# A change to a kernel

A Trainium2 kernel in raw Bass for eight cores. Each change is traced through the code before it is run; then its result is given, and at the end why.

## The inputs

From the reference program:

~~~python
kernel_name = 'mk_prb_d1_jaxref_2048_7d9f79'
def setup_inputs(seed: int = 0):
    np.random.seed(seed)
    _w = jnp.asarray
    def _L0_attn_setup():
        import jax, jax.numpy as jnp
        import numpy as np
        C = 8.0
        B, S, D = (4, 4096, 2048)
        key = jax.random.key(seed)
        k1, k2, k3, k4 = jax.random.split(key, 4)
        x = jax.random.normal(k1, (B, S, D), dtype=jnp.float32)
        std = 1.0 / np.sqrt(D)
        Wa = jax.random.normal(k2, (D, D), dtype=jnp.float32) * std
        Wx = jax.random.normal(k3, (D, D), dtype=jnp.float32) * std
        ba = jnp.zeros((D,), dtype=jnp.float32)
        bx = jnp.zeros((D,), dtype=jnp.float32)
        u = jax.random.uniform(k4, (D,), minval=0.9, maxval=0.999, dtype=jnp.float32)
        Lam = -jnp.log(u ** (-1.0 / C) - 1.0)
        return {'x': x, 'Wa': Wa, 'Wx': Wx, 'ba': ba, 'bx': bx, 'Lam': Lam}
    _L0_attn_in = _L0_attn_setup()
    def _L0_ffn_setup():
        import jax, jax.numpy as jnp
        import numpy as np
        RANK = 64
        SCALING = 1.0 / RANK
        TEMPERATURE = 1.0
        key = jax.random.key(seed)
        k_x, k_a, k_b, k_w = jax.random.split(key, 4)
        B_, S, D = (4, 2048, 2048)
        E, R, O = (8, RANK, 2048)
        x = jax.random.normal(k_x, (B_, S, D), dtype=jnp.float32)
        A = jax.random.normal(k_a, (E, R, D), dtype=jnp.float32) * (1.0 / np.sqrt(D))
        Bw = jax.random.normal(k_b, (E, O, R), dtype=jnp.float32) * 0.02
        Wr = jax.random.normal(k_w, (E, D), dtype=jnp.float32) * (1.0 / np.sqrt(D))
        br = jnp.zeros((E,), dtype=jnp.float32)
        return {'x': x, 'A': A, 'B': Bw, 'Wr': Wr, 'br': br}
    _L0_ffn_in = _L0_ffn_setup()
    _d = {
        "L0_attn_x": _L0_attn_in["x"],
        "L0_attn_Wa": _L0_attn_in["Wa"],
        "L0_attn_Wx": _L0_attn_in["Wx"],
        "L0_attn_ba": _L0_attn_in["ba"],
        "L0_attn_bx": _L0_attn_in["bx"],
        "L0_attn_Lam": _L0_attn_in["Lam"],
        "L0_ffn_A": _L0_ffn_in["A"],
        "L0_ffn_B": _L0_ffn_in["B"],
        "L0_ffn_Wr": _L0_ffn_in["Wr"],
        "L0_ffn_br": _L0_ffn_in["br"],
    }
    _x0 = _d["L0_attn_x"]
    _d["L0_attn_x"] = jax.random.normal(jax.random.fold_in(jax.random.key(seed), 1), (8, 2048, 2048), dtype=_x0.dtype)
    del _x0
    return _d
~~~

## The kernel

This version passes the check below. Parts that the changes do not touch are left out, as marked.

~~~python
import numpy as np
from contextlib import ExitStack
import concourse.bass as bass
import concourse.mybir as mybir
from concourse.bass_utils import run_bass_kernel_spmd
F32 = mybir.dt.float32
BF16 = mybir.dt.bfloat16
F16 = mybir.dt.float16
AF = mybir.ActivationFunctionType
ALU = mybir.AluOpType
AX = mybir.AxisListType.X
S = 2048
D = 2048
ER = 512
EPS = 1e-5
XS = 128.0
NC = 2
NR = 5
LA = 4
# ... lines 20 to 27 left out
class Queue:
# ... lines 29 to 32 left out
    def need(self, toks):
        for t in toks:
# ... lines 35 to 40 left out
            if self.met.get(id(sem), 0) < v:
                self.met[id(sem)] = v
                self.items.append(("wait", sem.h, v))
    def op(self, name, *args, after=(), inc=True, **kw):
        self.need(after)
        if inc:
            tok = self.sem.bump(1)
            self.items.append(("op", name, args, kw, self.sem.h, 1))
            return tok
        self.items.append(("op", name, args, kw, None, 0))
        return None
    def dma(self, out, in_, sem, after=()):
        self.need(after)
        tok = sem.bump(16)
        self.items.append(("dma", out, in_, sem.h))
        return tok
# ... lines 57 to 61 left out
            "stt": lambda: e.scalar_tensor_tensor,
            "scan": lambda: e.tensor_tensor_scan,
            "copy": lambda: e.tensor_copy, "memset": lambda: e.memset,
# ... lines 65 to 79 left out
def build_nc():
    nc = bass.Bass("TRN2", target_bir_lowering=False)
    def din(name, shape, dt=F32):
        return nc.dram_tensor(name, shape, dt, kind="ExternalInput").ap()
# ... lines 84 to 92 left out
    brb_d = din("brb", [128, 32])
    id_d = din("ident", [128, 128])
    on_d = din("ones", [128, 128])
    sel_d = din("selr", [128, 8])
    out = nc.dram_tensor("out", [D, S], F32, kind="ExternalOutput").ap()
    ad = nc.dram_tensor("ad", [16, 128, 1024], BF16, kind="Internal").ap()
    xnd = nc.dram_tensor("xnd", [D, 1024], F32, kind="Internal").ap()
    hgd = nc.dram_tensor("hgd", [2, 4, 128, 2048], BF16, kind="Internal").ap()
    top = ExitStack()
    def newsem(name):
        return Sem(top.enter_context(nc.semaphore(name)))
    def sb(name, shape, dt=F32):
        return top.enter_context(nc.sbuf_tensor(name, shape, dt))
    ident = sb("identf", [128, 128])
    ones = sb("onesf", [128, 128])
    selr = sb("selrf", [128, 8])
    brb = sb("brbf", [128, 32])
    ba = sb("ba_s", [128, 16])
    bx = sb("bx_s", [128, 16])
    lam = sb("lam_s", [128, 16])
    cng = sb("cng", [128, 16])
    epsb = sb("epsb", [128, 1])
    wrhl = sb("wrhl", [128, 512], BF16)
    car = sb("car", [128, 16])
    st6 = sb("st6", [128, 24])
    mv = [sb(f"mv{c}", [128, 16]) for c in range(NC)]
    sd = sb("sd", [128, 8])
# ... lines 120 to 137 stand in the diff
    btb = sb("btb", [128, 2048], BF16)
    wf = [sb(f"wf{j}", [128, 1024]) for j in range(6)]
    ch = [sb(f"ch{j}", [128, 512]) for j in range(19)]
    aux = [sb(f"aux{j}", [128, 512]) for j in range(2)]
    bank = [top.enter_context(nc.psum_tensor(f"pb{j}", [128, 512], F32))
            for j in range(8)]
    PE = Queue(newsem("q_pe"))
    ACT = Queue(newsem("q_act"))
    DVE = Queue(newsem("q_dve"))
    POOL = Queue(newsem("q_pool"))
    SP = Queue(newsem("q_sp"))
    def xc(j, kt, lo=False):
        t = xl[j] if lo else xh[j]
        return t[:, kt * 512:kt * 512 + 512]
    def ks(kt):
        return slice(kt * 128, kt * 128 + 128)
    def tcols(c, tb):
        return slice(c * 1024 + tb * 512, c * 1024 + tb * 512 + 512)
# ... lines 156 to 161 stand in the diff
    s_ar = [newsem(f"s_ar{j}") for j in range(16)]
    s_ad = [newsem(f"s_ad{j}") for j in range(16)]
    s_nd = [newsem(f"s_nd{j}") for j in range(2)]
    s_out = [newsem(f"s_out{j}") for j in range(4)]
    s_rg = [newsem(f"s_rg{j}") for j in range(NR)]
    s_aux = [newsem(f"s_aux{j}") for j in range(2)]
    s_stg = [newsem(f"s_stg{j}") for j in range(2)]
    x_ok = [[None] * 8 for _ in range(7)]
    x_free = [None] * 7
    row_free = [[None] * 8 for _ in range(7)]
    hg_ok = {}
    wf_free = [[] for _ in range(6)]
    ring_free = [[] for _ in range(NR)]
    ch_free = [[] for _ in range(19)]
# ... lines 176 to 199 stand in the diff
        if j == 0:
            w.append(st_hist.get("aggr"))
        t = DVE.op("bn_stats", st6[:, 6 * j:6 * j + 6], buf, after=w)
        if j == 3:
            st_hist["aggr"] = DVE.op("bn_aggr", mv[c][:, 2 * i:2 * i + 2],
                                     st6[:], after=[t])
            st_hist[(c, i)] = st_hist["aggr"]
# ... lines 207 to 213 stand in the diff
        for i in range(4):
            k = 8 * tb + 2 * i
            DVE.op("tensor_scalar", BCM[:, ks(i)], ident[:], mv[c][:, k:k + 1],
                   None, ALU.mult, after=w)
            r = DVE.op("tensor_scalar", BCR[:, ks(i)], ident[:], rs[:, i:i + 1],
                       XS, ALU.mult, ALU.mult, after=[r])
        st_hist["dg"] = r
        return r
    def bcast(dg):
# ... lines 223 to 229 left out
        bank_free[4], bank_free[5] = [m], [r]
        return [m, r]
    wh = [half(wf[j // 2], j % 2) for j in range(12)]
    XB = wh[:8]
    xb_free = {j: [] for j in range(8)}
    xb_idle = list(range(8))
    def xb_next():
        b = xb_idle.pop(0)
        return b, XB[b]
# ... lines 239 to 249 stand in the diff
    tmp_ok = [None] * 8
# ... lines 251 to 284 stand in the diff
    tr_done = {}
    def xn_tile(tb, i, hf):
        t = (xh if i < 2 else xl)[XN[tb][hf]]
# ... lines 288 to 306 stand in the diff
                   rsx[:, i:i + 1], ALU.mult, ALU.mult, after=[r])
# ... lines 308 to 331 stand in the diff
        b, B12 = xb_next()
        t = ACT.op("activation", B12, bank[0][:], AF.Copy, after=[p1, xb_free[b]])
        bank_free[0] = [t]
        f1, f2 = combos(kt, B12, t, bank[2][:], p2)
        xb_give(b, f1)
        bank_free[2] = f2
    nd_ok = {}
    x1_ld, x2_ld = {}, {}
    def xn_load(tb, kt):
        b, v = xb_next()
        ld = SP.dma(v, xnd[ks(kt), tb * 512:tb * 512 + 512], s_wh[b],
                    after=[xb_free[b], nd_ok[tb, kt]])
        return b, v, ld
# ... lines 345 to 351 stand in the diff
        (b1, B12, l1), (b2, B22, l2) = x2_ld[kt]
        f1, f2 = combos(kt, B12, l1, B22, l2)
        xb_give(b1, f1)
        xb_give(b2, f2)
    KORD = [k for i in range(8) for k in (i, i + 8)]
    HB = (4, 5, 6, 7)
    RB = 3
    AST = (0, 1, 2)
    rg = [half(r[:].bitcast(F32), j) for r in ring for j in range(2)]
    btf = btb[:].bitcast(F32)
    AR = [x.bitcast(BF16) for x in
          rg[0:4] + wh[8:12] + [half(btf, 0), half(btf, 1)] + rg[4:10]]
    a_ld, a_ok, a_done, ad_ok = {}, {}, {}, {}
    ar_free = [[] for _ in range(16)]
    def a_load(n):
        f = AST[n % 3]
        kt = KORD[n]
# ... lines 369 to 378 stand in the diff
    def a_again(n):
        a_ok[n] = [SP.dma(AR[n], ad[n], s_ar[n], after=[ad_ok[n], ar_free[n]])]
    h_mov = []
    h_done = {}
    def h_step(c, tb, n):
        kt = KORD[n]
        if n == 0:
            h_mov.clear()
        hi, lo = half(AR[n], 0), half(AR[n], 1)
# ... lines 388 to 395 left out
        for e in range(4):
            for i, (w, m) in enumerate(((hi, mh), (hi, ml), (lo, mh))):
                p = PE.op("matmul", bank[HB[e]][:], w[:, ks(e)], m,
# ... lines 399 to 402 left out
                          inc=(i == 2 and (e == 3 or n == 15)))
# ... lines 404 to 406 left out
        ar_free[n] = [p] + ([ad_ok[n]] if c == 0 else [])
        if n % 4 == 3:
            for i in range(2):
                for g in range(4):
                    k, m0, m1 = h_mov[n - 3 + g]
                    r = PE.op("matmul", bank[RB][32 * g:32 * g + 32, :],
                              wrhl[:, k * 32:k * 32 + 32], m1 if i else m0,
# ... lines 414 to 502 stand in the diff
        y = u % 2 == 1
        ITEMS.append((u, "P6"))
        ITEMS += [(u, "H0")] if y else []
        ITEMS.append((u, "P5"))
        ITEMS += [(u, "H1")] if y else []
        ITEMS.append((u, "P7"))
        ITEMS += [(u, "H2")] if y else []
# ... lines 510 to 515 left out
    NP = len(ITEMS)
# ... lines 517 to 522 left out
    def gate_phase(c, background):
        slot_n[0] = 0
        roles = {0: {"A11": 4, "A12": 5, "A21": 0, "A22": 1, "S1": 2, "S2": 3}}
# ... lines 526 to 529 left out
        ld, made, idle, split_tok, slot, prod, post = {}, {}, {}, {}, {}, {}, {}
# ... lines 531 to 537 left out
        def combine(q):
            if q >= NP:
                return
            u, name = ITEMS[q]
            r = roles[u]
            if name == "P6":
                t = DVE.op("tensor_tensor", wf[r["S1"]][:], wf[r["A21"]][:],
                           wf[r["A22"]][:], ALU.add,
                           after=[ld[u, "A21"], ld[u, "A22"],
                                  idle.get((u, "S1")), wf_free[r["S1"]]])
                made[u, "S1"] = t
                made[u, "S2"] = DVE.op("tensor_tensor", wf[r["S2"]][:],
                                       wf[r["S1"]][:], wf[r["A11"]][:],
                                       ALU.subtract,
                                       after=[t, ld[u, "A11"],
                                              idle.get((u, "S2")),
                                              wf_free[r["S2"]]])
                wf_free[r["S1"]] = wf_free[r["S2"]] = []
            if name == "P7":
                made[u, "S3"] = DVE.op("tensor_tensor", wf[r["A21"]][:],
                                       wf[r["A11"]][:], wf[r["A21"]][:],
                                       ALU.subtract, after=[made[u, "S1"]])
            if name == "P3":
                made[u, "S4"] = DVE.op("tensor_tensor", wf[r["A12"]][:],
# ... lines 562 to 572 stand in the diff
            if name[0] == "H":
                kb = int(name[1])
                hg_ld[u, kb] = SP.dma(ring[s][:], hgd[c, kb], s_rg[s],
# ... lines 576 to 591 stand in the diff
                if name == "P4":
                    for x in range(6):
                        wf_free[x] = [h, p, made[u, "S4"]] + split_tok[u, "P3"]
                return
            if name == "P5":
                load(n, "A11", [h, p])
            if name == "P7":
                load(n, "A12", [made[u, "S3"], made[u, "S2"], split_tok[u, "P1"]])
                load(n, "A21", [h, p])
            if name == "P3":
                load(n, "A22", [made[u, "S4"], split_tok[u, "P6"]])
# ... lines 603 to 608 stand in the diff
            hi, lo = ring[s][:, 0:1024], ring[s][:, 1024:2048]
            if name[0] == "H":
                kb = int(name[1])
                for o in range(2):
                    bh = btb[:, o * 1024 + kb * 128:o * 1024 + kb * 128 + 128]
                    bl = btb[:, o * 1024 + 512 + kb * 128:
                             o * 1024 + 512 + kb * 128 + 128]
                    for tb in range(2):
                        b = YBK[2 * o + tb]
                        mh, ml = half(hi, tb), half(lo, tb)
                        for i, (wt, m) in enumerate(((bh, mh), (bh, ml), (bl, mh))):
                            p = PE.op("matmul", bank[b][:], wt, m,
# ... lines 621 to 625 left out
                                      inc=(i == 2 and (kb == 3 or (o == 1 and tb == 1))))
# ... lines 627 to 674 left out
        a_t, s_t, sx_t, i_t, r_t, h_t, u_t, y_ok, bt_ok = (
            {}, {}, {}, {}, {}, {}, {}, {}, {})
# ... lines 677 to 746 left out
        def after_product(q):
# ... lines 748 to 756 left out
            if not isx:
# ... lines 758 to 780 left out
                elif name == "P3":
                    t = add_out(u, "P3", S2B, AB[1])
                    a_t[1] = sig(AB[1], ch[AB[1]][:], ba, h1, t)
                elif name == "P4":
                    t = sig(AB[2], bank[u % 2][:], ba, h2, prod[u, "P4"])
                    bank_free[u % 2] = [t]
                    a_t[2] = t
                    for blk, ht in ((0, h1), (3, h2), (1, h1), (2, h2)):
# ... lines 789 to 795 stand in the diff
                i_add = add_out(u, "P2", S1B, IB[0])
                for blk in range(4):
                    s_t[blk] = ACT.op("activation", ch[SB[blk]][:],
                                      ch[AB[blk]][:], AF.Square,
                                      after=[a_t[blk], ch_free[SB[blk]]])
                    ch_free[SB[blk]] = []
                i_t[0] = i_add
            elif name == "P6":
                for blk in range(4):
# ... lines 805 to 808 left out
                    s_t[blk] = ACT.op("activation", ch[SB[blk]][:],
                                      ch[SB[blk]][:], AF.Sqrt, scale=-1.0,
                                      bias=1.0, after=[s_t[blk]])
# ... lines 812 to 842 left out
                    stores()
                    scan(hp, 3)
                    finish(hp, 3)
                    stores()
        done = [0]
# ... lines 848 to 921 stand in the diff
                load(0, "A22", None)
            h_step(c, 1, n)
            if n == 8:
# ... lines 925 to 964 stand in the diff
    loaded = []
    aux_at = [0, 0]
    bc = {"tb": 0, "stage": 0, "tok": None, "last": []}
    def later_tokens(t, wa):
        while loaded and loaded[0][2] <= t - 2:
            task, b, _, ld = loaded.pop(0)
            if task[0] == "st":
# ... lines 972 to 985 left out
        tb = bc["tb"]
# ... lines 987 to 995 left out
        for b in range(2):
# ... lines 997 to 999 left out
            if bc["stage"] == 2 and norms[tb]:
                _, kt = norms[tb].pop(0)
                ld = SP.dma(aux[b][:], xT[ks(kt), tcols(1, tb)], s_aux[b],
                            after=[aux_free[b]])
                loaded.append((("nm", tb, kt), b, t, ld))
            elif todo:
# ... lines 1006 to 1008 left out
                ld = SP.dma(aux[b][:], xin[row:row + 128,
                                           (n % 4) * 512:(n % 4) * 512 + 512],
                            s_aux[b], after=[aux_free[b]])
                loaded.append((task, b, t, ld))
    tails = {}
    bgt = [0]
# ... lines 1015 to 1021 stand in the diff
            if name == "P7":
                for j in range(8):
                    xb_free[j] = list(wf_free[j // 2])
                for n in range(8):
# ... lines 1026 to 1031 stand in the diff
                for n in (4, 5, 6, 7):
                    ar_free[n] = list(wf_free[4 + (n - 4) // 2])
# ... lines 1034 to 1056 stand in the diff
        for q in range(NP):
            step(q)
    for p in range(6):
# ... lines 1060 to 1083 stand in the diff
    for i in range(2):
        SP.need([(s_stg[i], s_stg[i].n)])
    for i in range(16):
        POOL.need([(s_ad[i], s_ad[i].n)])
    for i in range(2):
        POOL.need([(s_nd[i], s_nd[i].n)])
# ... lines 1090 to 1116 left out
    lam = np.asarray(inputs["L0_attn_Lam"], f32)
# ... lines 1118 to 1123 left out
    selr = np.zeros((128, 8), f32)
# ... lines 1125 to 1136 left out
        "brb": np.ascontiguousarray(np.tile(br.reshape(1, 8), (128, 4))),
# ... lines 1138 to 1152 left out
~~~

## The check

Each version is built for the chip and then run in the instruction-level simulator with its race detector on. The run must end, and the outputs must be finite and agree with the reference within bounds. A version can fail by a data race, a semaphore race, a deadlock, NaN or inf, wrong values, a read of memory that it has not written, or a refusal by the build. The simulator fills memory that was never written with NaN and refuses most reads of bytes that still belong to an earlier tile.

## Change 1, to the kernel above

~~~diff
--- before.py
+++ after.py
@@ -120,18 +120,18 @@
     rs = sb("rs", [128, 8])
     rsx = sb("rsx", [128, 8])
     nbx = sb("nbx", [128, 8])
-    g_lt = sb("g_lt", [128, 32])
-    g_ls = sb("g_ls", [128, 32])
-    g_ex = sb("g_ex", [128, 32])
-    g_pr = sb("g_pr", [128, 32])
-    g_pm = sb("g_pm", [128, 32])
-    g_c1 = sb("g_c1", [128, 32])
-    g_c2 = sb("g_c2", [128, 32])
-    g_g = sb("g_g", [128, 32])
-    g_mx = sb("g_mx", [128, 4])
-    g_sm = sb("g_sm", [128, 4])
-    g_rc = sb("g_rc", [128, 4])
-    g_tm = sb("g_tm", [128, 4])
+    g_lt = sb("g_lt", [128, 64])
+    g_ls = sb("g_ls", [128, 64])
+    g_ex = sb("g_ex", [128, 64])
+    g_pr = sb("g_pr", [128, 64])
+    g_pm = sb("g_pm", [128, 64])
+    g_c1 = sb("g_c1", [128, 64])
+    g_c2 = sb("g_c2", [128, 64])
+    g_g = sb("g_g", [128, 64])
+    g_mx = sb("g_mx", [128, 8])
+    g_sm = sb("g_sm", [128, 8])
+    g_rc = sb("g_rc", [128, 8])
+    g_tm = sb("g_tm", [128, 8])
     xh = [sb(f"xh{j}", [128, 4096], F16) for j in range(7)]
     xl = [sb(f"xl{j}", [128, 4096], F16) for j in range(7)]
     ring = [sb(f"ring{j}", [128, 2048], BF16) for j in range(NR)]
@@ -156,6 +156,7 @@
     def half(t, j):
         return t[:, j * 512:j * 512 + 512]
     s_cst = newsem("s_cst")
+    s_id = newsem("s_id")
     s_wf = [newsem(f"s_wf{j}") for j in range(6)]
     s_wh = [newsem(f"s_wh{j}") for j in range(12)]
     s_ch = [newsem(f"s_ch{j}") for j in range(18)]
@@ -176,24 +177,30 @@
     aux_free = [[], []]
     bank_free = [[] for _ in range(8)]
     btb_free = []
-    for t, d in ((ident, id_d), (ones, on_d), (selr, sel_d), (brb, brb_d),
+    id_ok = SP.dma(ident[:], id_d, s_id)
+    eps_ok = DVE.op("memset", epsb[:], EPS)
+    z = DVE.op("memset", wrhl[:], 0.0)
+    sq0 = ACT.op("activation", sd[:, 0:1], epsb[:], AF.Sqrt, after=[eps_ok])
+    for t, d in ((ones, on_d), (selr, sel_d), (brb, brb_d),
                  (ba, ba_d), (bx, bx_d), (lam, lam_d)):
         cst = ACT.dma(t[:], d, s_cst)
     wrf = ch[17]
     wr_ld = ACT.dma(wrf[:, 0:128], wr_d, s_ch[17])
-    eps_ok = DVE.op("memset", epsb[:], EPS)
-    e1 = ACT.op("activation", cng[:], lam[:], AF.Exp, scale=-1.0, after=[cst])
-    e2 = ACT.op("activation", lam[:], cng[:], AF.Ln, bias=1.0, after=[e1])
-    cng_ok = ACT.op("activation", cng[:], lam[:], AF.Copy, scale=-8.0, after=[e2])
-    z = DVE.op("memset", wrhl[:], 0.0)
     def wr_view(o):
         return bass.AP(wrhl, o, [[512, 128], [32, 16], [1, 8]])
-    wr_src = bass.AP(wrf, 0, [[512, 128], [8, 16], [1, 8]])
-    wr1 = ACT.op("activation", wr_view(0), wr_src, AF.Copy, after=[wr_ld, z])
-    wr_ok = DVE.op("tensor_tensor", wr_view(8), wr_src, wr_view(0),
-                   ALU.subtract, after=[wr_ld, wr1])
-    ch_free[17] = [wr_ok]
-    sq0 = ACT.op("activation", sd[:, 0:1], epsb[:], AF.Sqrt, after=[eps_ok])
+    late = {}
+    def router_weights():
+        src = bass.AP(wrf, 0, [[512, 128], [8, 16], [1, 8]])
+        t = ACT.op("activation", wr_view(0), src, AF.Copy, after=[wr_ld, z])
+        p = DVE.op("tensor_tensor", wr_view(8), src, wr_view(0), ALU.subtract,
+                   after=[wr_ld, t])
+        ch_free[17] = [p]
+        late["wr"] = [t, p]
+    def decay_rates():
+        t = ACT.op("activation", cng[:], lam[:], AF.Exp, scale=-1.0, after=[cst])
+        t = ACT.op("activation", lam[:], cng[:], AF.Ln, bias=1.0, after=[t])
+        late["cng"] = ACT.op("activation", cng[:], lam[:], AF.Copy, scale=-8.0,
+                             after=[t])
     st_hist = {}
     def stat_sum(c, i, j, buf, ld):
         w = [ld]
@@ -207,7 +214,7 @@
         return t
     BCM, BCR = ch[7], ch[18]
     def bcast_diag(c, tb, free):
-        w = [st_hist[(c, 4 * tb + 3)], st_hist.get("dg"), cst, free]
+        w = [st_hist[(c, 4 * tb + 3)], st_hist.get("dg"), id_ok, free]
         var = bass.AP(mv[c], 8 * tb + 1, [[16, 128], [2, 4]])
         t = ACT.op("activation", sd[:, 0:4], var, AF.Sqrt, bias=epsb[:], after=w)
         r = DVE.op("reciprocal", rs[:, 0:4], sd[:, 0:4], after=[t])
@@ -239,11 +246,12 @@
     def xb_give(b, toks):
         xb_free[b] = list(toks)
         xb_idle.append(b)
-    def split(src, ready, j, kt):
-        w = [ready, x_free[j], row_free[j][kt]]
-        t = ACT.op("activation", xc(j, kt), src, AF.Copy, after=w)
+    def cast(src, ready, j, kt):
+        return ACT.op("activation", xc(j, kt), src, AF.Copy,
+                      after=[ready, x_free[j], row_free[j][kt]])
+    def residue(src, t, j, kt):
         p = DVE.op("tensor_tensor", xc(j, kt, True), src, xc(j, kt),
-                   ALU.subtract, after=w + [t])
+                   ALU.subtract, after=[t, x_free[j], row_free[j][kt]])
         x_ok[j][kt] = [t, p]
         return [t, p]
     TMP = (3, 4, 5, 6, 7, 8, 9, 10)
@@ -251,34 +259,44 @@
     chx = [t[:].bitcast(F16) for t in ch]
     def tmp_view(kt, lo):
         return half(chx[TMP[kt]], 1 if lo else 0)
+    owed = []
+    def pay():
+        while owed:
+            owed.pop(0)()
     def combos(kt, B12, n1, B22, n2):
         w = [n1, ch_free[TMP[kt]]]
-        t = ACT.op("activation", tmp_view(kt, False), B12, AF.Copy, after=w)
-        d12 = DVE.op("tensor_tensor", tmp_view(kt, True), B12,
-                     tmp_view(kt, False), ALU.subtract, after=w + [t])
-        tmp_ok[kt] = [t, d12]
-        s22 = split(B22, n2, 6, kt)
+        c12 = ACT.op("activation", tmp_view(kt, False), B12, AF.Copy, after=w)
+        c22 = cast(B22, n2, 6, kt)
         b3, T1 = xb_next()
         q = DVE.op("tensor_tensor", T1, B12, xc(0, kt), ALU.subtract,
                    after=[n1, xb_free[b3], x_ok[0][kt]])
         q = DVE.op("tensor_tensor", T1, T1, xc(0, kt, True), ALU.subtract, after=[q])
+        pay()
+        cT1 = cast(T1, q, 5, kt)
+        d12 = DVE.op("tensor_tensor", tmp_view(kt, True), B12,
+                     tmp_view(kt, False), ALU.subtract, after=w + [c12])
+        tmp_ok[kt] = [c12, d12]
+        s22 = residue(B22, c22, 6, kt)
         b4, T3 = xb_next()
         q3 = DVE.op("tensor_tensor", T3, B22, B12, ALU.subtract,
                     after=[n1, n2, xb_free[b4]])
-        sT1 = split(T1, q, 5, kt)
+        cT3 = cast(T3, q3, 2, kt)
         b5, T2 = xb_next()
         q2 = DVE.op("tensor_tensor", T2, B22, T1, ALU.subtract,
                     after=[n2, q, xb_free[b5]])
-        xb_give(b4, split(T3, q3, 2, kt))
-        xb_give(b3, sT1 + [q2])
+        cT2 = cast(T2, q2, 1, kt)
+        xb_give(b3, residue(T1, cT1, 5, kt) + [q2])
+        xb_give(b4, residue(T3, cT3, 2, kt))
         b6, X3 = xb_next()
         q4 = DVE.op("tensor_tensor", X3, xc(4, kt), T2, ALU.subtract,
                     after=[q2, xb_free[b6], x_ok[4][kt]])
         q5 = DVE.op("tensor_tensor", X3, X3, xc(4, kt, True), ALU.add, after=[q4])
-        xb_give(b5, split(T2, q2, 1, kt) + [q4])
-        xb_give(b6, split(X3, q5, 3, kt))
-        return [t, d12, q3], s22 + [q2, q3]
+        cX3 = cast(X3, q5, 3, kt)
+        xb_give(b5, residue(T2, cT2, 1, kt) + [q4])
+        owed.append(lambda: xb_give(b6, residue(X3, cX3, 3, kt)))
+        return [c12, d12, q3], s22 + [q2, q3]
     XN = {0: (2, 5), 1: (1, 3)}
+    LF = (0, 1, 2, 3, 4, 5, 0, 1, 2, 3, 0, 1, 2, 3, 0, 1)
     land_free = [[] for _ in range(6)]
     land = {}
     xn_ok = {}
@@ -288,19 +306,21 @@
         return bass.AP(t, 0, [[4096, 128], [1, 4096]]).bitcast(F32).rearrange(
             "p (k c) -> p k c", k=8)[:, :, (i % 2) * 128:(i % 2) * 128 + 128]
     def land_load(p):
-        f = p % 6
+        f = LF[p]
         row = (p // 2) * 128
         land[p] = SP.dma(wf[f][:], xin[row:row + 128,
                                        (p % 2) * 1024:(p % 2) * 1024 + 1024],
                          s_wf[f], after=[land_free[f]])
-    def norm_tile(i):
+    def tile_sums(i):
         for j in range(4):
             p = 2 * i + j // 2
-            a = stat_sum(0, i, j, half(wf[p % 6], j % 2), land[p])
-        a = st_hist[(0, i)]
-        t = ACT.op("activation", sd[:, i:i + 1], mv[0][:, 2 * i + 1:2 * i + 2],
-                   AF.Sqrt, bias=epsb[:], after=[a, sq0])
-        r = DVE.op("reciprocal", rs[:, i:i + 1], sd[:, i:i + 1], after=[t])
+            stat_sum(0, i, j, half(wf[LF[p]], j % 2), land[p])
+        late["sd", i] = ACT.op("activation", sd[:, i:i + 1],
+                               mv[0][:, 2 * i + 1:2 * i + 2], AF.Sqrt,
+                               bias=epsb[:], after=[st_hist[(0, i)], sq0])
+    def norm_tile(i):
+        r = DVE.op("reciprocal", rs[:, i:i + 1], sd[:, i:i + 1],
+                   after=[late["sd", i]])
         r = DVE.op("tensor_scalar", rsx[:, i:i + 1], rs[:, i:i + 1], XS, None,
                    ALU.mult, after=[r])
         r = DVE.op("stt", nbx[:, i:i + 1], mv[0][:, 2 * i:2 * i + 1], -1.0,
@@ -308,24 +328,29 @@
         for h in range(2):
             p = 2 * i + h
             t = ACT.op("activation", xn_tile(i // 4, i % 4, h),
-                       wf[p % 6][:].rearrange("p (k c) -> p k c", k=8),
+                       wf[LF[p]][:].rearrange("p (k c) -> p k c", k=8),
                        AF.Identity, scale=rsx[:, i:i + 1], bias=nbx[:, i:i + 1],
                        after=[r])
-            land_free[p % 6] = [t]
-        xn_ok[i // 4, i % 4] = t
+            land_free[LF[p]] = [t]
+            xn_ok[i // 4, i % 4, h] = t
     def transposed(tb, kt, b):
         for i in range(4):
             p = PE.op("matmul", bank[b][:, ks(i)],
                       xn_tile(tb, i, kt // 8)[:, kt % 8, :], ident[:],
                       start=True, stop=True, skip_group_check=True,
-                      after=[cst, xn_ok[tb, i], bank_free[b]], inc=(i == 3))
+                      after=[id_ok, xn_ok[tb, i, kt // 8], bank_free[b]], inc=(i == 3))
         row_free[XN[tb][kt // 8]][kt % 8] = p
         return p
+    first_cast = {}
     def x_first0(n):
         kt = KORD[n]
         b = n % 3
         p = transposed(0, kt, b)
-        bank_free[b] = split(bank[b][:], p, 0 if kt < 8 else 4, kt % 8)
+        first_cast[n] = cast(bank[b][:], p, 0 if kt < 8 else 4, kt % 8)
+    def x_first0_lo(n):
+        kt = KORD[n]
+        bank_free[n % 3] = residue(bank[n % 3][:], first_cast[n],
+                                   0 if kt < 8 else 4, kt % 8)
     def x_second0(kt):
         p1 = transposed(1, kt, 0)
         p2 = transposed(1, kt + 8, 2)
@@ -345,7 +370,11 @@
     def x_first1(n):
         kt = KORD[n]
         b, v, ld = x1_ld[n]
-        xb_give(b, split(v, ld, 0 if kt < 8 else 4, kt % 8))
+        first_cast[n] = cast(v, ld, 0 if kt < 8 else 4, kt % 8)
+    def x_first1_lo(n):
+        kt = KORD[n]
+        b, v, ld = x1_ld[n]
+        xb_give(b, residue(v, first_cast[n], 0 if kt < 8 else 4, kt % 8))
     def x_second1_load(kt):
         x2_ld[kt] = (xn_load(1, kt), xn_load(1, kt + 8))
     def x_second1(kt):
@@ -369,10 +398,13 @@
         a_ld[n] = SP.dma(ch[f][:], apk[ks(kt), :], s_ch[f], after=[ch_free[f]])
     def a_row(n):
         f = AST[n % 3]
-        hi, lo = half(AR[n], 0), half(AR[n], 1)
-        w = [a_ld[n], ar_free[n]]
-        t = ACT.op("activation", hi, ch[f][:], AF.Copy, after=w)
-        p = DVE.op("tensor_tensor", lo, ch[f][:], hi, ALU.subtract, after=w + [t])
+        first_cast["a", n] = ACT.op("activation", half(AR[n], 0), ch[f][:],
+                                    AF.Copy, after=[a_ld[n], ar_free[n]])
+    def a_row_lo(n):
+        f = AST[n % 3]
+        t = first_cast["a", n]
+        p = DVE.op("tensor_tensor", half(AR[n], 1), ch[f][:], half(AR[n], 0),
+                   ALU.subtract, after=[a_ld[n], ar_free[n], t])
         ch_free[f] = [t, p]
         a_ok[n] = [t, p]
         ad_ok[n] = POOL.dma(ad[n], AR[n], s_ad[n], after=[t, p])
@@ -414,89 +446,100 @@
                               start=(n == 3 and i == 0),
                               stop=(n == 15 and i == 1),
                               skip_group_check=True, tile_position=(0, 32 * g),
-                              after=[wr1, wr_ok,
+                              after=[late["wr"],
                                      bank_free[RB] if n == 3 else None],
                               inc=(i == 1 and g == 3))
             h_done[4] = r
-    def h_out(buf, free):
+    def h_out(blocks, lgb):
         ok = []
         for e in range(4):
+            b = blocks[e]
+            w = [h_done[e], ch_free[b]]
             if e % 2 == 0:
-                t = ACT.op("activation", buf["H"][e], bank[HB[e]][:], AF.Copy,
-                           after=[h_done[e], free["H"][e]])
+                t = ACT.op("activation", ch[b][:], bank[HB[e]][:], AF.Copy, after=w)
             else:
-                t = DVE.op("copy", buf["H"][e], bank[HB[e]][:],
-                           after=[h_done[e], free["H"][e]])
+                t = DVE.op("copy", ch[b][:], bank[HB[e]][:], after=w)
             bank_free[HB[e]] = [t]
             ok.append(t)
-        lg = ACT.op("activation", buf["LG"], bank[RB][:], AF.Copy,
-                    after=[h_done[4], free["LG"]])
+        lg = ACT.op("activation", ch[lgb][:], bank[RB][:], AF.Copy,
+                    after=[h_done[4], ch_free[lgb]])
         bank_free[RB] = [lg]
         return lg, ok
-    def g4(t):
-        return bass.AP(t, 0, [[32, 128], [8, 4], [1, 8]])
-    def g4b(t):
-        return bass.AP(t, 0, [[4, 128], [1, 4], [0, 8]])
-    def g4s(t, o):
-        return bass.AP(t, o, [[32, 128], [8, 4]])
-    def logits_t(buf, lg, gb):
-        for j in range(4):
-            p = PE.op("matmul", bank[gb][:, j * 8:j * 8 + 8], buf["LG"][:, ks(j)],
+    def g8(t):
+        return bass.AP(t, 0, [[64, 128], [8, 8], [1, 8]])
+    def g8b(t):
+        return bass.AP(t, 0, [[8, 128], [1, 8], [0, 8]])
+    def g8s(t, o):
+        return bass.AP(t, o, [[64, 128], [8, 8]])
+    def logits_t(lgs):
+        for j in range(8):
+            lg, b = lgs[j // 4]
+            p = PE.op("matmul", bank[4][:, j * 8:j * 8 + 8], ch[b][:, ks(j % 4)],
                       selr[:], start=True, stop=True, skip_group_check=True,
-                      after=[lg, cst, bank_free[gb]], inc=(j == 3))
+                      after=[lg, cst, bank_free[4]], inc=(j == 7))
         return p
-    def gates(p, gb):
-        t = DVE.op("stt", g_lt[:], bank[gb][:, 0:32], 1.0 / XS, brb[:], ALU.mult,
-                   ALU.add, after=[p, cst])
-        bank_free[gb] = [t]
-        m = DVE.op("reduce_max", g_mx[:], g4(g_lt), axis=AX, after=[t])
-        t = DVE.op("tensor_tensor", g4(g_ls), g4(g_lt), g4b(g_mx), ALU.subtract,
+    def gates(p):
+        for h in range(2):
+            t = DVE.op("stt", g_lt[:, 32 * h:32 * h + 32],
+                       bank[4][:, 32 * h:32 * h + 32], 1.0 / XS, brb[:],
+                       ALU.mult, ALU.add, after=[p, cst])
+        bank_free[4] = [t]
+        m = DVE.op("reduce_max", g_mx[:], g8(g_lt), axis=AX, after=[t])
+        t = DVE.op("tensor_tensor", g8(g_ls), g8(g_lt), g8b(g_mx), ALU.subtract,
                    after=[m])
-        t = ACT.op("activation", g_ex[:], g_ls[:], AF.Exp, after=[t])
-        t = DVE.op("reduce_sum", g_sm[:], g4(g_ex), axis=AX, after=[t])
+        x = ACT.op("activation", g_ex[:], g_ls[:], AF.Exp, after=[t])
+        q0 = DVE.op("memset", g_pm[:], -1.0)
+        return [x, q0]
+    def gates_end(w):
+        x, q0 = w
+        t = DVE.op("reduce_sum", g_sm[:], g8(g_ex), axis=AX, after=[x])
         t = DVE.op("reciprocal", g_rc[:], g_sm[:], after=[t])
-        t = DVE.op("tensor_tensor", g4(g_pr), g4(g_ex), g4b(g_rc), ALU.mult,
+        t = DVE.op("tensor_tensor", g8(g_pr), g8(g_ex), g8b(g_rc), ALU.mult,
                    after=[t])
-        q = DVE.op("memset", g_pm[:], -1.0)
+        q = q0
         for e in range(7):
-            q = DVE.op("tensor_max", g4s(g_pm, e + 1), g4s(g_pm, e),
-                       g4s(g_pr, e), after=[t, q])
-        m = DVE.op("tensor_max", g_tm[:], g4s(g_pm, 7), g4s(g_pr, 7), after=[q])
+            q = DVE.op("tensor_max", g8s(g_pm, e + 1), g8s(g_pm, e),
+                       g8s(g_pr, e), after=[t, q])
+        m = DVE.op("tensor_max", g_tm[:], g8s(g_pm, 7), g8s(g_pr, 7), after=[q])
         a = DVE.op("tensor_tensor", g_c1[:], g_pr[:], g_pm[:], ALU.is_gt, after=[q])
-        b = DVE.op("tensor_tensor", g4(g_c2), g4(g_pr), g4b(g_tm), ALU.is_ge,
+        b = DVE.op("tensor_tensor", g8(g_c2), g8(g_pr), g8b(g_tm), ALU.is_ge,
                    after=[m])
         t = DVE.op("tensor_tensor", g_c1[:], g_c1[:], g_c2[:], ALU.mult,
                    after=[a, b])
         return DVE.op("stt", g_g[:], g_pr[:], 1.0 / (64.0 * XS), g_c1[:],
                       ALU.mult, ALU.mult, after=[t])
-    def gate_rows(e, ok, buf, free, gb):
-        gv = bass.AP(g_g, 2 * e, [[32, 128], [8, 4], [1, 2], [0, 64]])
-        gx = buf["GX"]
+    GXB = (18, 10)
+    gx_free = [None, None]
+    def gate_rows(tb, e, ok, b):
+        gv = bass.AP(g_g, 32 * tb + 2 * e, [[64, 128], [8, 4], [1, 2], [0, 64]])
+        x = GXB[tb]
+        gx = ch[x][:]
         t = DVE.op("copy", gx.rearrange("p (j e r) -> p j e r", j=4, e=2), gv,
-                   after=[ok, free["GX"]])
+                   after=[ok, gx_free[tb], ch_free[x]])
         for j in range(4):
-            p = PE.op("matmul", bank[gb][:, ks(j)], gx[:, ks(j)], ident[:],
+            p = PE.op("matmul", bank[b][:, ks(j)], gx[:, ks(j)], ident[:],
                       start=True, stop=True, skip_group_check=True,
-                      after=[t, cst, bank_free[gb]], inc=(j == 3))
-        free["GX"] = [p]
+                      after=[t, id_ok, bank_free[b]], inc=(j == 3))
+        gx_free[tb] = p
         return p
-    def gated(c, tb, e, buf, free, h_ok, p, gb):
-        i = e % 2
-        hf = buf["H"][e]
-        t = DVE.op("tensor_tensor", hf, hf, bank[gb][:], ALU.mult,
-                   after=[h_ok[e], p])
-        bank_free[gb] = [t]
-        sg = buf["SG"][i]
+    def gated(c, tb, e, blk, h_ok, p, b):
+        i = tb
+        hf = ch[blk][:]
+        t = DVE.op("tensor_tensor", hf, hf, bank[b][:], ALU.mult,
+                   after=[h_ok, p])
+        bank_free[b] = [t]
+        sg = aux[i][:].bitcast(BF16)
         hi, lo = half(sg, 0), half(sg, 1)
-        h = ACT.op("activation", hi, hf, AF.Copy, after=[t, free["SG"][i]])
-        q = DVE.op("tensor_tensor", lo, hf, hi, ALU.subtract,
-                    after=[t, h, free["SG"][i]])
-        o = hgd[c, e].rearrange("p (w t n) -> p w t n", w=2, t=2)[:, :, tb, :]
-        s = ACT.dma(o, sg.rearrange("p (w n) -> p w n", w=2), s_stg[i],
-                    after=[h, q])
-        free["SG"][i] = [s]
-        hg_ok[c, e, tb] = s
-        return [h, q, s]
+        h = ACT.op("activation", hi, hf, AF.Copy, after=[t, aux_free[i]])
+        def end():
+            q = DVE.op("tensor_tensor", lo, hf, hi, ALU.subtract, after=[t, h])
+            o = hgd[c, e].rearrange("p (w t n) -> p w t n", w=2, t=2)[:, :, tb, :]
+            s = SP.dma(o, sg.rearrange("p (w n) -> p w n", w=2), s_stg[i],
+                       after=[h, q])
+            aux_free[i] = [s]
+            hg_ok[c, e, tb] = s
+            ch_free[blk] = [h, q]
+        return end
     UNITS = 16
     ITEMS = [(0, "P1"), (0, "P2")]
     for u in range(UNITS):
@@ -562,11 +605,13 @@
                                        wf[r["A12"]][:], wf[r["S2"]][:],
                                        ALU.subtract,
                                        after=[made[u, "S2"], split_tok[u, "P2"]])
-        def prep(q):
+        SRC = {"P1": ("A11", "A11"), "P2": ("A12", "A12"), "P6": ("S2", "S2"),
+               "P5": ("S1", "S1"), "P7": ("A21", "S3"), "P3": ("A12", "S4"),
+               "P4": ("A22", "A22")}
+        def weights(q):
             if q >= NP:
                 return
             u, name = ITEMS[q]
-            r = roles[u]
             s = slot_n[0] % NR
             slot_n[0] += 1
             slot[q] = s
@@ -576,16 +621,20 @@
                                       after=[ring_free[s], hg_ok[c, kb, 0],
                                              hg_ok[c, kb, 1]])
                 return
-            src, ok = {"P1": ("A11", "A11"), "P2": ("A12", "A12"),
-                       "P6": ("S2", "S2"), "P5": ("S1", "S1"),
-                       "P7": ("A21", "S3"), "P3": ("A12", "S4"),
-                       "P4": ("A22", "A22")}[name]
+            src, ok = SRC[name]
             tok = ld[u, ok] if ok[0] == "A" else made[u, ok]
+            hi = ring[s][:, 0:1024]
+            split_tok[u, name] = [ACT.op("activation", hi, wf[roles[u][src]][:],
+                                         AF.Copy, after=[tok, ring_free[s]])]
+        def weights_lo(q):
+            if q >= NP or ITEMS[q][1][0] == "H":
+                return
+            u, name = ITEMS[q]
+            s = slot[q]
             hi, lo = ring[s][:, 0:1024], ring[s][:, 1024:2048]
-            w = [tok, ring_free[s]]
-            h = ACT.op("activation", hi, wf[r[src]][:], AF.Copy, after=w)
-            p = DVE.op("tensor_tensor", lo, wf[r[src]][:], hi, ALU.subtract,
-                        after=w + [h])
+            h = split_tok[u, name][0]
+            p = DVE.op("tensor_tensor", lo, wf[roles[u][SRC[name][0]]][:], hi,
+                       ALU.subtract, after=[h, ring_free[s]])
             split_tok[u, name] = [h, p]
             n = u + 1
             if n >= UNITS:
@@ -603,6 +652,9 @@
                 idle[n, "S1"] = [h, p]
             if name == "P4":
                 idle[n, "S2"] = [h, p]
+        def prep(q):
+            weights(q)
+            weights_lo(q)
         def product(q):
             u, name = ITEMS[q]
             s = slot[q]
@@ -789,7 +841,7 @@
                         a_t[blk] = ACT.op("activation", ch[AB[blk]][:],
                                           ch[AB[blk]][:], AF.Exp,
                                           scale=cng[:, ht:ht + 1],
-                                          after=[a_t[blk], cng_ok])
+                                          after=[a_t[blk], late["cng"]])
                     bt_split(hp, 1)
                 return
             if name == "P2":
@@ -848,74 +900,74 @@
         def step(q):
             combine(q + LA + 1)
             product(q)
-            prep(q + LA)
+            weights(q + LA)
             after_product(q)
+            weights_lo(q + LA)
             background(q)
             done[0] = q + 1
         def begin():
             load(0, "A11", None)
             load(0, "A12", None)
         return begin, prep, product, after_product, load, combine, step
-    def half_b(ap):
-        return ap.bitcast(BF16)
-    def g_bufs(blocks, f):
-        w = [ch[j][:] for j in blocks]
-        b = {"LG": w[0], "H": w[1:5], "GX": w[5], "SG": [half_b(w[6]), half_b(w[7])]}
-        fr = {"LG": f[0], "H": f[1:5], "GX": f[5], "SG": [f[6], f[7]]}
-        return b, fr
-    GB1 = (11, 12, 13, 14, 15, 16, 17, 2)
-    GB2 = (6, 7, 8, 9, 10, 11, 12, 18)
+    HT = ((11, 12, 15, 16), (6, 7, 8, 9))
+    LT = (14, 17)
     def x_and_h(c, gp):
         begin, prep, product, after_product, load, combine, step = gp
         for n in range(16):
             if c == 0:
+                if 1 <= n < 5:
+                    norm_tile(3 + n)
+                if n < 3:
+                    land_load(10 + 2 * n)
+                    land_load(11 + 2 * n)
                 if n < 4:
-                    for p in (10 + 2 * n, 11 + 2 * n):
-                        if p < 16:
-                            land_load(p)
-                if n + 4 < 16:
-                    a_load(n + 4) if n + 4 >= 3 else None
-                if n < 4:
-                    norm_tile(4 + n)
-                if n == 1:
-                    for k in (4, 5, 6, 7):
-                        ar_free[k] = list(land_free[4 + (k - 4) // 2])
-                if n == 3:
+                    tile_sums(4 + n)
+                if n + 3 < 16:
+                    x_first0(n + 3)
+                    a_row(n + 3)
+                if n + 2 < 16:
+                    x_first0_lo(n + 2)
+                    a_row_lo(n + 2)
+                if n + 5 < 16:
+                    a_load(n + 5)
+                if n == 2:
+                    router_weights()
+                if n == 4:
                     for j in range(8):
                         xb_free[j] = list(land_free[j // 2])
-                if n + 2 < 16:
-                    x_first0(n + 2)
-                if n + 2 < 16:
-                    a_row(n + 2)
-                if n == 10:
-                    x_second0(0)
-                if n == 13:
-                    x_second0(1)
+                    decay_rates()
+                if n in (6, 10, 14):
+                    x_second0((n - 6) // 4)
             else:
-                if n + 10 < 16:
-                    x1_ld[n + 10] = xn_load(0, KORD[n + 10])
+                if n + 11 < 16:
+                    x1_ld[n + 11] = xn_load(0, KORD[n + 11])
+                if n + 7 < 16:
+                    x_first1(n + 7)
                 if n + 6 < 16:
-                    x_first1(n + 6)
-                if n + 6 < 16:
+                    x_first1_lo(n + 6)
                     a_again(n + 6)
+                if n in (6, 9, 12):
+                    x_second1_load((n - 6) // 3)
                 if n in (8, 11, 14):
-                    x_second1_load((n - 8) // 3)
-                if n in (10, 13):
-                    x_second1((n - 10) // 3)
+                    x_second1((n - 8) // 3)
             h_step(c, 0, n)
-        buf, free = g_bufs(GB1, [list(ch_free[j]) for j in GB1])
-        lg, hok = h_out(buf, free)
-        gts = None
+        lgs, hoks = [], []
+        lg, hok = h_out(HT[0], LT[0])
+        lgs.append((lg, LT[0]))
+        hoks.append(hok)
+        if c == 1:
+            x_second1_load(3)
         for n in range(16):
             kt = n // 2
-            if n % 2 == 0 and kt + 2 < 8:
+            if n % 2 == 0 and kt + 3 < 8:
                 if c == 0:
-                    x_second0(kt + 2)
+                    x_second0(kt + 3)
                 else:
-                    x_second1(kt + 2)
-                    if kt + 3 < 8:
-                        x_second1_load(kt + 3)
-            if n == 12:
+                    x_second1(kt + 3)
+                    if kt + 4 < 8:
+                        x_second1_load(kt + 4)
+            if n == 10:
+                pay()
                 for w in range(4):
                     wf_free[w] = xb_free[2 * w] + xb_free[2 * w + 1]
                 load(0, "A21", None)
@@ -925,40 +977,48 @@
                 wf_free[4] = ar_free[4] + ar_free[5]
                 wf_free[5] = ar_free[6] + ar_free[7]
                 begin()
-            if n == 3:
-                gts = gates(logits_t(buf, lg, 1), 1)
-            if n in (5, 7, 9, 11):
-                e = (n - 5) // 2
-                last = gated(c, 0, e, buf, free, hok,
-                             gate_rows(e, gts, buf, free, 1), 1)
             if n in (11, 13):
                 s = (n - 11) // 2
                 ring_free[s] = ar_free[2 * s] + ar_free[2 * s + 1]
                 prep(s)
+            if n == 13:
+                combine(2)
         for s in (2, 3, 4):
             ring_free[s] = ar_free[6 + 2 * s] + ar_free[7 + 2 * s]
         btb_free[:] = ar_free[8] + ar_free[9]
-        al = last + free["SG"][0] + free["SG"][1] + free["GX"] + [gts]
-        for j in GB1:
-            ch_free[j] = list(al)
         hd = [h_done[e] for e in range(5)]
         for b in TMP:
             ch_free[b] = ch_free[b] + hd
-    def tail_gates(c):
-        buf, free = g_bufs(GB2, [list(ch_free[j]) for j in GB2])
-        lg, hok = h_out(buf, free)
+        lg, hok = h_out(HT[1], LT[1])
+        lgs.append((lg, LT[1]))
+        hoks.append(hok)
+        return lgs, hoks
+    def all_gates(c, lgs, hoks):
         st = {}
+        ROWS = {2: 0, 3: 1, 4: 2, 5: 3}
         def run(q):
             if q == 0:
-                st["g"] = gates(logits_t(buf, lg, 4), 4)
-            elif q in (1, 2, 3, 4):
-                e = q - 1
-                last = gated(c, 1, e, buf, free, hok,
-                             gate_rows(e, st["g"], buf, free, 4), 4)
-                if e == 3:
-                    al = last + free["SG"][0] + free["SG"][1] + free["GX"]
-                    for j in GB2:
-                        ch_free[j] = list(al)
+                st["p"] = logits_t(lgs)
+            if q == 1:
+                st["w"] = gates(st["p"])
+            if q == 2:
+                st["g"] = gates_end(st["w"])
+                for b in LT:
+                    ch_free[b] = [st["p"]]
+            if q - 1 in ROWS:
+                e = ROWS[q - 1]
+                ends = [gated(c, tb, e, HT[tb][e], hoks[tb][e], st["r", tb],
+                              4 + 2 * (e % 2) + tb) for tb in range(2)]
+            if q in ROWS:
+                e = ROWS[q]
+                for tb in range(2):
+                    st["r", tb] = gate_rows(tb, e, st["g"], 4 + 2 * (e % 2) + tb)
+            if q - 1 in ROWS:
+                for f in ends:
+                    f()
+                if q == 6:
+                    for i in range(2):
+                        ch_free[GXB[i]] = [gx_free[i]]
         return run
     todo = [("st", n) for n in range(32)]
     norms = {tb: [(tb, kt) for kt in KORD] for tb in range(2)}
@@ -1015,7 +1075,7 @@
     def bg0(q):
         tails[0](q)
         u, name = ITEMS[q]
-        if q >= 6 and not (bc["tb"] == 2):
+        if q >= 7 and not (bc["tb"] == 2):
             later_tokens(bgt[0], u % 2 == 0 and name != "P1")
             bgt[0] += 1
         if u == UNITS - 1:
@@ -1026,6 +1086,7 @@
                     x1_ld[n] = xn_load(0, KORD[n])
             if name == "H2":
                 x_first1(0)
+                x_first1(1)
             if name == "H3":
                 for s in (0, 1):
                     ar_free[2 * s] = ar_free[2 * s + 1] = list(ring_free[s])
@@ -1034,23 +1095,28 @@
                 ar_free[8] = ar_free[9] = list(btb_free)
                 for n in range(4):
                     a_again(n)
-                x_first1(1)
+                x_first1_lo(0)
+                x_first1(2)
+                x_first1(3)
             if name == "P3":
-                for n in (2, 3, 4):
-                    x_first1(n)
-                for n in (8, 9):
+                for n in (1, 2, 3):
+                    x_first1_lo(n)
+                x_first1(4)
+                x_first1(5)
+                for n in (8, 9, 10):
                     x1_ld[n] = xn_load(0, KORD[n])
                 for n in (4, 5):
                     a_again(n)
             if name == "P4":
-                x_first1(5)
+                x_first1_lo(4)
+                x_first1_lo(5)
+                x_first1(6)
                 for s in (2, 3, 4):
                     ar_free[6 + 2 * s] = ar_free[7 + 2 * s] = list(ring_free[s])
     def bg1(q):
         tails[1](q)
     def go_on(gp):
         begin, prep, product, after_product, load, combine, step = gp
-        combine(2)
         for q in range(2, LA):
             combine(q + 1)
             prep(q)
@@ -1060,24 +1126,34 @@
         land_load(p)
     for n in range(3):
         a_load(n)
+    tile_sums(0)
     for i in range(4):
+        if i < 3:
+            tile_sums(i + 1)
         norm_tile(i)
         for p in (6 + 2 * i, 7 + 2 * i):
             if p < 10:
                 land_load(p)
     a_row(0)
     x_first0(0)
-    a_load(3)
     x_first0(1)
     a_row(1)
+    a_row_lo(0)
+    x_first0_lo(0)
+    x_first0_lo(1)
+    a_row_lo(1)
+    a_load(3)
+    a_load(4)
+    x_first0(2)
+    a_row(2)
     gp0 = gate_phase(0, bg0)
-    x_and_h(0, gp0)
-    tails[0] = tail_gates(0)
+    hl = x_and_h(0, gp0)
+    tails[0] = all_gates(0, *hl)
     go_on(gp0)
     xb_idle.sort()
     gp1 = gate_phase(1, bg1)
-    x_and_h(1, gp1)
-    tails[1] = tail_gates(1)
+    hl = x_and_h(1, gp1)
+    tails[1] = all_gates(1, *hl)
     go_on(gp1)
     for b in range(4):
         SP.need([(s_out[b], s_out[b].n)])
~~~

### Trace

1. The diff, in order.
   - Gate scratch `g_*` is widened to 64 and 8 columns.
   - `s_id` is new. The identity load moves to SP, and the Exp/Ln and router splits become `decay_rates` and `router_weights`.
   - `split` becomes `cast` plus `residue`. `combos` is reordered, with an `owed` list.
   - `LF` replaces `p % 6`. `norm_tile` is split into `tile_sums` and `norm_tile`, and `xn_ok` is keyed by half.
   - `x_first0`, `x_first1` and `a_row` each gain a `_lo` part.
   - `h_out`, `logits_t`, `gates`, `gate_rows` and `gated` are rewritten for both token blocks. They use `HT`, `LT`, `GXB`, banks 4 to 7, and `aux` for staging.
   - `prep` becomes `weights` and `weights_lo`.
   - `x_and_h` is rescheduled, `tail_gates` becomes `all_gates`, and `later_tokens` in `bg0` starts at q 7. The tail and the startup are reordered.

2. Constants. `cst` is now the last of seven DMAs on `s_cst`, and a wait on it needs the full 112. `ident` has its own `id_ok`, used by `bcast_diag`, `transposed` and `gate_rows`. `late["wr"]` is set at n=2 and first read at n=3 (`n % 4 == 3`). `late["cng"]` is set at n=4 and read in the gate phase. These close.

3. Landing buffers. Does `LF` overwrite a tile too early?
   - Loads 6 and 7 go to wf0/1 after `norm_tile(0)`, and loads 8 and 9 go to wf2/3 after `norm_tile(1)`.
   - At n=0, loads 10 and 11 go to wf0/1 after `norm_tile(3)` (p 6, 7).
   - At n=1, loads 12 and 13 go to wf2/3 after `norm_tile(4)`. At n=2, loads 14 and 15 go to wf0/1 after `norm_tile(5)`.
   - Each takes `land_free`, so all close.

4. The removed `ar_free[k] = list(land_free[4 + ...])`. AR[4..7] are halves of wf4/5, last read by `norm_tile(2)` on ACT. Before `a_row(4)` at n=1, ACT has run the casts of `x_first0(0)` and `x_first0(1)`. Those wait on PE, and PE waited on `xn_ok[0, 2, 0]` and `xn_ok[0, 2, 1]`. The order holds transitively.

5. `xb` pool with `owed`.
   - In chunk 0, `x_second0` holds five buffers and returns four, and the fifth comes back in the next `pay()`. Seven are idle between calls.
   - In chunk 1, idle is 3 at the end of the tail, 3 through n=4, 5 then 3 at n=6, and 5 before `x_second1(0)` at n=8, which takes four in all.
   - The last call is at n=8 of the second loop and `pay()` is at n=10, so eight are back. `pop(0)` never meets an empty list.

6. PSUM banks 0 to 2 in chunk 0. `x_first0(n)` writes `bank[n % 3]`. `bank_free[n % 3]` is now set only in `x_first0_lo(n)`, by `residue(bank[n % 3][:], ...)`.
   - The loop emits `x_first0(n + 3)` and then `x_first0_lo(n + 2)`.
   - For `x_first0` against itself: `x_first0(3)` at n=0 uses bank 0, and lo(0) was emitted at startup. `x_first0(5)` at n=2 uses bank 2, and lo(2) was emitted at n=0. `x_first0(15)` at n=12 uses bank 0, and lo(12) was emitted at n=10. These close.

7. Does `x_second0` respect a bank whose residue is still to come? It runs `transposed(1, kt, 0)` and `transposed(1, kt + 8, 2)`, at `if n in (6, 10, 14)`.
   - n=10: `x_first0(13)` has bank 1 pending. Bank 0 was released by lo(12) in this trip and bank 2 by lo(11). Closed.
   - n=14: no `x_first0` remains and lo(15) ran at n=13. Closed.
   - n=6: `x_first0(9)` is emitted in this trip and 9 % 3 = 0, so its transposes fill bank 0 and `cast` is put on ACT. `x_first0_lo(8)` then releases bank 2. `x_first0_lo(9)` belongs to n=7.
   - `x_second0(0)`, still at n=6, starts `transposed(1, 0, 0)` on bank 0.

8. What that PE write waits for: `after=[id_ok, xn_ok[tb, i, kt // 8], bank_free[b]]`.
   - `bank_free[0]` still holds the tokens of lo(6), emitted at n=4. `xn_ok[1, i, 0]` ends with `norm_tile(7)` at n=4, an ACT token earlier than the cast for n=9. `id_ok` is old.
   - Between the two groups of PE instructions, the printed lines put only `a_row(9)`, the two lo parts for 8, and `a_load(11)`. None is on PE.
   - So PE may write bank 0 immediately after its own transposes of item 9, while the ACT cast of item 9, which waits for those transposes, reads bank 0. Nothing orders the two.

9. The reader to come. At n=7 `residue(bank[0][:], first_cast[9], 4, 4)` (KORD[9] = 12) waits for the cast, `x_free` and `row_free`. PE has overwritten bank 0 with the second block's transpose before this, and nothing makes PE wait for the read. The later copy `ACT.op("activation", B12, bank[0][:], ...)` is a read and restores nothing. The low part would be taken from foreign data, which is wrong. The Trainium skill's PSUM page says a TensorE write and a ScalarE or VectorE access to one bank and quadrant at once is an unarbitrated collision.

10. Remaining places, briefly.
    - `gate_rows` uses banks 4 to 7 with `bank_free`. H0 is item 10, so its `weights` call is at q=6, and `hg_ok[c, 0, tb]` is set at q=3.
    - `aux` is waited for through `aux_free`, and later loads start at q=7 after the staging at q=6.
    - Whether the gate phase touches ch 14 to 17 before `ch_free` is refreshed rests on lines that are left out.
    - Every wait names an earlier token, so no cycle appears.

11. Weighing. The fault at n=6 is present on every schedule: PE's write to bank 0 has no wait on the ACT cast or on the DVE residue of item 9. The race detector should meet this before any output is compared, and wrong values would be the second effect. The forecast is a data race in PSUM bank 0.

Verdict before the run: it fails with a data race (chance of passing: 4 in 100).

### Result

The version failed with a data race.

~~~text
PsumBankConflict: PSUM bank conflict (core 0): Activation READ(pb0) and the earlier PE WRITE(pb0) both use PSUM bank 0, partitions 0-31, and nothing orders them: the earlier instruction is PE instruction #124 and engine Activation is only synchronized with PE instructions through #120.
Prior Instruction I-1316 :  PE Matmult out=[dt.float32@pb0_set+384:[[512, 128], [1, 128]]] in=[dt.float32@identf_set:[[128, 128], [1, 128]], dt.float32@xl1_set+128:[[2048, 128], [1, 128]]] start_tensor_calc=True stop_tensor_calc=True tile_size=(128, 128) tile_position=(0, 0)  update:S[q_pe]++1
Current Instruction I-9226 : ACT Activation out=[dt.float16@xh4_set+2048:[[4096, 128], [1, 512]]] in=[dt.float32@pb0_set:[[512, 128], [1, 512]], 0, 1, 0] func=ActivationFunctionType.Copy  update:S[q_act]++1
~~~

## Trying a fix

Steps 7 to 9 found it: PE's `xl1_set+128` to `pb0_set+384` is i=3 of `transposed(1, 0, 0)`; ACT's `xh4_set+2048` is item 9's cast, needing PE #124, with PE synchronised through #120. The first `x_second0` must follow `x_first0_lo(9)`; n=7 supplies that.

~~~diff
--- before.py
+++ after.py
@@ -937,5 +937,5 @@
                         xb_free[j] = list(land_free[j // 2])
                     decay_rates()
-                if n in (6, 10, 14):
+                if n in (7, 10, 14):
                     x_second0((n - 6) // 4)
             else:
~~~

At n=7 only item 10 is pending, in bank 1; lo(9) and lo(8) have released banks 0 and 2. `(n - 6) // 4` still gives 0, 1, 2, and n=10 and n=14 were already clear. The buffer count stays within eight, since the first call merely moves one trip later. The remaining risk is a second fault in the gate phase, where some of the blocks 11 to 17 are now held longer and the lines using them are left out. Chance of passing: 77 in 100.

The patched version passed the check.

The run confirms that the first `x_second0` at n=7 closes the reported race and that the schedule ends with agreeing outputs; the patched version was not run on a chip. It cures the fault and gives up only that call's place at n=6. No other printed `x_second0` call needs mending. "Must follow `x_first0_lo(9)`" is stricter than the rule: with `x_first0_lo(8)` moved up, the call could also stand between it and `x_first0(9)`, which would then wait for the new token of bank 0 (not run). "needing PE #124" is wrong: item 9's cast needs only its own transposes, through #120. Of blocks "11 to 17", 13 is left unused by the new gates, and 11 and 12 are released no later than before.

## Why change 1 failed

A free token read when an instruction is put on a queue must already cover every reader of the bank's last content that no other wait or queue order puts before the write. The Trainium skill's PSUM page says why on a chip: colliding accesses are not arbitrated and reads return wrong data. In the passing kernel `x_first0` took its token from `split`, both reads included, in the same call, so no other writer could come between. The late residue would also read the other block's transpose.

The trace in hindsight. The forecast was right. Steps 7 and 8 decided it. Step 9's residue is a second victim of the same write: it stands on DVE behind the ops of `combos` that wait for that transpose (not run).

Step 2 is false in "the last of seven DMAs" and "the full 112". With `ident` moved to SP the list holds six (ones, selr, brb, ba, bx, lam), so the full count is 96. The verdict does not depend on it.

Step 10's "H0 is item 10" rests on left-out lines, and its doubt about ch 14 to 17 stayed open. The patch touches neither, and the patched version passed.

To carry over. When a change splits a buffer's last read into a later call that alone renews its free token, check every other writer placed between the two calls: here, for each trip of `x_second0`, which item modulo 3 still awaits its residue.
